# A change to a kernel

A Trainium2 kernel in raw Bass. Each change is traced through the code before it is run; then its result is given, and at the end why.

## The inputs

From the reference program:

~~~python
kernel_name = 'mk_audio_tower_d1_tok_audfeat256_r4_ce6d4f'
~~~

The reference program's inputs, by name, type and shape:

~~~text
x: float32 [8, 750, 64]
L0_tok_W_qry: float32 [64, 64]
L0_tok_W_key: float32 [64, 64]
L0_tok_v: float32 [64]
L0_tok_b: float32 [64]
L0_attn_q_weight: float32 [64, 64]
L0_ffn_gate_w: float32 [64, 16]
L0_ffn_gate_b: float32 [16]
L0_ffn_w1: float32 [16, 64, 128]
L0_ffn_w2: float32 [16, 64, 128]
L0_ffn_w3: float32 [16, 128, 64]
~~~

## The kernel

This version passes the check below. Parts that the changes do not touch are left out, as marked.

~~~python
from contextlib import ExitStack
import concourse.bass as bass
from concourse import mybir
F32 = mybir.dt.float32
F32R = mybir.dt.float32r
ALU = mybir.AluOpType
ACT = mybir.ActivationFunctionType
AX = mybir.AxisListType
NB, L, C = 8, 750, 64
WIN = 9
NW = L - WIN + 1
TW, NT = 108, 7
TL = NW - (NT - 1) * TW
KW = TW + WIN - 1
NPAIR = NB // 2
NWP = NT * TW
HALF = NW // 2
NQ = 372
BK = 4 * TW
SEG = 84
QW = 764
KXW = SEG * WIN
E, HID = 16, 128
TOK = NB * NW
CH, NCH = 496, 12
TOKP = CH * NCH
C_HALF = 4
YT = CH // 4
GB = NB // 2
NPE = E // 2
BIG = 3.0e38
AHEAD, DMA_AHEAD = 1, 16
def tile_n(t):
    return TW if t < NT - 1 else TL
def build(nc, x, wq_tok, wk_tok, v_tok, b_tok, q_weight, gate_w, gate_b, w1, w2, w3, out):
    ctx = ExitStack()
    place = [16512]
    def at(name, shape, dt=F32, offset=None):
        size = 4
        for n in shape[1:]:
            size *= n
        if offset is None:
            offset = place[0]
            place[0] += (size + 31) // 32 * 32
        return nc.alloc_sbuf_tensor_at(name, list(shape), dt, offset=offset)
# ... lines 46 to 60 left out
    w_f = [at(f"w{k}_f", [128, E * HID]) for k in (1, 2)]
    w_hi = [at(f"w{k}_hi", [128, E, HID], F32R) for k in (1, 2)]
    w_lo = [at(f"w{k}_lo", [128, E, HID], F32R) for k in (1, 2)]
# ... lines 64 to 68 left out
    x_t = at("x_t", [128, 2, L])
# ... lines 70 to 91 left out
    o_t = at("o_t", [C, NWP])
    assert place[0] <= t_base
    bn_c = at("bn_c", [TW, NT, C])
    assert place[0] <= a_end
    place[0] = t_base
    x3 = at("x3", [128, TOKP], F32R)
# ... lines 98 to 109 left out
    d_t = at("d_t", [NT * E, NB, TW])
    assert place[0] <= t_end
    place[0] = a_base
    sil = [at(f"sil{k}", [HID, CH]) for k in range(2)]
# ... lines 114 to 118 left out
    h2_c = at("h2_c", [YT, 4, C])
    fin = at("fin", [YT, 4, C])
    assert place[0] <= tail_base
    h2_d = nc.dram_tensor("h2_d", [TOKP, C], F32).ap()
    dt_d = nc.dram_tensor("dt_d", [E, TOKP], F32).ap()
    ps = ctx.enter_context(nc.psum_tensor("ps", [128, 8, 512], F32))
    def sem(name):
        return ctx.enter_context(nc.semaphore(name))
    tok_loaded, w_loaded, pool_const, dve_const, act_const = (
        sem(n) for n in ("tok_loaded", "w_loaded", "pool_const", "dve_const", "act_const"))
    sums_read = sem("sums_read")
    w_split = sem("w_split")
    x_loaded = [sem(f"x_loaded{p}") for p in range(NPAIR)]
    xt_ps, xt_sb, q_ps, q_sb, k_ps, k_sb = (sem(n) for n in ("xt_ps", "xt_sb", "q_ps", "q_sb", "k_ps", "k_sb"))
    sum_done, tanh_done, sc_ps, sc_sb, sct_ps, wt_copied = (
        sem(n) for n in ("sum_done", "tanh_done", "sc_ps", "sc_sb", "sct_ps", "wt_copied"))
    shifted, exp_done, wt_ready, band_ready, bt_ps = (
        sem(n) for n in ("shifted", "exp_done", "wt_ready", "band_ready", "bt_ps"))
    bt_sb, h_ps, h_sb = (sem(n) for n in ("bt_sb", "h_ps", "h_sb"))
    mean_ready, sq_ready, var_ready, rstd_ready, xn_ready = (
        sem(n) for n in ("mean_ready", "sq_ready", "var_ready", "rstd_ready", "xn_ready"))
    xs_loaded, kt_ps, khi_sb, klo_sb, qq_ps, qhi_sb, qlo_sb = (
        sem(n) for n in ("xs_loaded", "kt_ps", "khi_sb", "klo_sb", "qq_ps", "qhi_sb", "qlo_sb"))
    s_ps, sig_done, av_done, o_sb, ot_ps, h2_ready, h2_stored = (
        sem(n) for n in ("s_ps", "sig_done", "av_done", "o_sb", "ot_ps", "h2_ready", "h2_stored"))
    mean2, sq2, var2, rstd2, xn2_ready, x2t_ps, x2hi_sb, x2_ready, x3_stored = (
        sem(n) for n in ("mean2", "sq2", "var2", "rstd2", "xn2_ready", "x2t_ps", "x2hi_sb", "x2_ready", "x3_stored"))
    gate_ps, gate_sb, b_init, routed, rw_ready, disp_ready, dt_ps, dt_sb, dt_stored = (
        sem(n) for n in ("gate_ps", "gate_sb", "b_init", "routed", "rw_ready", "disp_ready", "dt_ps", "dt_sb",
                         "dt_stored"))
    pad_stored = sem("pad_stored")
    h_ready, sil_done, prod_done, out_done, scale_done, add_done, y_done, fin_done = (
        sem(n) for n in ("h_ready", "sil_done", "prod_done", "out_done", "scale_done", "add_done", "y_done",
                         "fin_done"))
    db_loaded = [sem(f"db_loaded{k}") for k in range(4)]
    h2_loaded, out_stored = sem("h2_loaded"), sem("out_stored")
    dve_step, pool_step = sem("dve_step"), sem("pool_step")
    out_rows = out.rearrange("b n c -> (b n) c")
    N_TOK_LOADS, N_W_LOADS = 2 * 2 + 2, 2 * 5 + 2
    block = ctx.enter_context(nc.Block())
    @block.sync
    def _(sp):
# ... lines 161 to 167 left out
        def load(dst, src):
            sp.dma_start(dst, src).then_inc(w_loaded, 16)
        for half in halves:
            load(qw_f[half, 0:C], q_weight)
            load(qw_f[half, C:128], q_weight)
            load(gw_f[half, :], gate_w)
            for w, dst in ((w1, w_f[0]), (w2, w_f[1])):
                load(dst[half, :].rearrange("d (e h) -> d e h", h=HID), w.rearrange("e d h -> d e h"))
        load(gb_row[:], gate_b.rearrange("(a e) -> a e", a=1).broadcast_to([TW, E]))
        load(w3_s[:], w3.rearrange("e h o -> h e o"))
        def stage_in(b, par):
            sp.wait_ge(xs_loaded, b * 32)
            for k in range(2):
                sp.dma_start(xs[par][:, :, k, :], xn_all[:, bass.ds(b, 1), :, :].rearrange("p a t c -> p (a t) c")
                             ).then_inc(xs_loaded, 16)
        def store_h2(b):
            sp.wait_ge(h2_ready, b + 1)
            rows = h2_d[bass.ds(b * NW, (NT - 1) * TW), :].rearrange("(t p) c -> p t c", p=TW)
            sp.dma_start(rows, h2_s[:, 0:NT - 1, :]).then_inc(h2_stored, 16)
            sp.dma_start(h2_d[bass.ds(b * NW + (NT - 1) * TW, TL), :], h2_s[0:TL, NT - 1, :]).then_inc(h2_stored, 16)
        def store_x3(b):
            sp.wait_ge(x2_ready, b + 1)
            sp.dma_start(x3[:, bass.ds(b * NW, NW)].bitcast(F32), x2_s[:, 0:NW].bitcast(F32)).then_inc(x3_stored, 16)
        def step(b, par, more, tail, lag):
            if lag:
                store_x3(b - 2)
            if tail:
                store_h2(b - 1)
            if more:
                sp.wait_ge(av_done, (b + 1) * NT)
                stage_in(b + 2, par)
        sp.wait_ge(sums_read, 1)
        sp.wait_ge(xn_ready, 1)
        sp.wait_ge(xt_sb, NPAIR)
        sp.wait_ge(k_ps, NPAIR)
        stage_in(0, 0)
        stage_in(1, 1)
        sp.wait_ge(xn_ready, NPAIR)
        sp.wait_ge(b_init, 1)
        sp.dma_start(h2_d[TOK:TOKP, :], zrow[0:TOKP - TOK, :]).then_inc(pad_stored, 16)
        sp.dma_start(dt_d[:, TOK:TOKP], zrow[:, 0:TOKP - TOK]).then_inc(pad_stored, 16)
        step(0, 0, True, False, False)
        step(1, 1, True, True, False)
        with sp.Fori(0, 2) as i:
            step(i * 2 + 2, 0, True, True, True)
            step(i * 2 + 3, 1, True, True, True)
        step(6, 0, False, True, True)
        step(7, 1, False, True, True)
        def store_dt(g):
            sp.wait_ge(dt_sb, g + 1)
            for b in range(g * GB, (g + 1) * GB):
                rows = bass.AP(dt_d.tensor, dt_d.offset + b * NW, [[TW, NT - 1], [TOKP, E], [1, TW]])
                sp.dma_start(rows, d_t[0:(NT - 1) * E, b, :]).then_inc(dt_stored, 16)
                sp.dma_start(dt_d[:, b * NW + (NT - 1) * TW:(b + 1) * NW],
                             d_t[(NT - 1) * E:NT * E, b, 0:TL]).then_inc(dt_stored, 16)
        def load_db(c, p):
            src = dt_d[2 * p:2 * p + 2, bass.ds(c * CH, CH)].unsqueeze(1).broadcast_to([2, C, CH])
            sp.dma_start(db[p % 4][:], src).then_inc(db_loaded[p % 4], 16)
        def load_h2(c):
            rows = h2_d[bass.ds(c * CH, CH), :].rearrange("(j p) c -> p j c", p=YT)
            sp.dma_start(h2_c[:, :, :], rows).then_inc(h2_loaded, 16)
        def chunk(c, late=False):
            for p in range(NPE):
                sp.wait_ge(scale_done, c * NPE + p - 3)
                load_db(c, p)
                if late and p == 4:
                    store_dt(1)
                if p == 6:
                    sp.wait_ge(fin_done, c + AHEAD)
                    sp.dma_start(out_rows[bass.ds((c - 1) * CH, CH), :].rearrange("(j p) c -> p j c", p=YT),
                                 fin[:, :, :]).then_inc(out_stored, 16)
                    load_h2(c)
# ... lines 240 to 270 left out
    def _(pool):
# ... lines 272 to 292 left out
        nc.gpsimd.affine_select(out=band[:], in_=band[:], compare_op=ALU.is_ge, fill=0.0, base=WIN - 1,
                                pattern=[[-1, 13 * WIN]], channel_multiplier=1).then_inc(pool_const, 1)
        def norm_a(p):
            h = h_all[:, bass.ds(p * 2, 2), :, :].rearrange("q b t c -> q (b t) c")
            pool.wait_ge(mean_ready, p + 1)
            nc.gpsimd.tensor_tensor(ln_c[:], h, ln_s[:, 0, :].unsqueeze(2).broadcast_to([TW, 2 * NT, C]),
                                    ALU.subtract).then_inc(pool_step, 1)
            pool.wait_ge(pool_step, p + 1)
            nc.gpsimd.tensor_tensor(ln_sq[:], ln_c[:], ln_c[:], ALU.mult).then_inc(sq_ready, 1)
        def bands(p):
            pool.wait_ge(wt_ready, p + 1)
            if p:
                pool.wait_ge(bt_ps, p * 4)
            m = band[:].rearrange("q (u r) -> q u r", r=WIN).unsqueeze(1).broadcast_to([TW, NT, 13, WIN])
            for b in range(2):
                f = wt[:, b, :, :].unsqueeze(2).broadcast_to([TW, NT, 13, WIN])
                nc.gpsimd.tensor_tensor(band_a[:, b * NT:(b + 1) * NT, :].rearrange("q n (u r) -> q n u r", r=WIN),
                                        f, m, ALU.mult).then_inc(band_ready, 1)
        def rstd_a(p):
            pool.wait_ge(var_ready, p + 1)
            nc.gpsimd.tensor_tensor(ln_s[:, 3, :], ln_s[:, 2, :], neg_half[:], ALU.pow).then_inc(rstd_ready, 1)
        for p in range(NPAIR):
            bands(p)
            if p > 1:
                rstd_a(p - 2)
            if p > 0:
                norm_a(p - 1)
        rstd_a(NPAIR - 2)
        norm_a(NPAIR - 1)
        rstd_a(NPAIR - 1)
        def centre(b):
            pool.wait_ge(mean2, b + 1)
            nc.gpsimd.tensor_tensor(bn_c[:], h2_s[:], bn_s[:, 0, :].unsqueeze(2).broadcast_to([TW, NT, C]),
                                    ALU.subtract).then_inc(pool_step, 1)
            pool.wait_ge(pool_step, b + NPAIR + 1)
            nc.gpsimd.tensor_tensor(bn_sq[:], bn_c[:], bn_c[:], ALU.mult).then_inc(sq2, 1)
        def normed(b):
            pool.wait_ge(var2, b + 1)
            nc.gpsimd.tensor_tensor(bn_s[:, 3, :], bn_s[:, 2, :], neg_half[:, 0:NT], ALU.pow).then_inc(rstd2, 1)
            pool.wait_ge(rstd2, b + 1)
            pool.wait_ge(x2t_ps, b + AHEAD)
            nc.gpsimd.tensor_tensor(xn2[:], bn_c[:].unsqueeze(2).broadcast_to([TW, NT, 2, C]),
                                    bn_s[:, 3, :].unsqueeze(2).unsqueeze(3).broadcast_to([TW, NT, 2, C]),
                                    ALU.mult).then_inc(xn2_ready, 1)
# ... lines 337 to 339 left out
        def chunk(c, first):
            for p in range(1, NPE):
                pool.wait_ge(scale_done, c * NPE + p + 1)
                pool.wait_ge(add_done, c * 7 + p - 1)
                if p < NPE - 1:
                    nc.gpsimd.tensor_tensor(acc[:], acc[:], res[p % 2][:], ALU.add).then_inc(add_done, 1)
                else:
                    if not first:
                        pool.wait_ge(y_done, c)
                    nc.gpsimd.tensor_tensor(acc_f[:], acc[:], res[p % 2][:], ALU.add).then_inc(add_done, 1)
# ... lines 350 to 357 left out
    def _(act):
        def twice(v):
            return v.rearrange("(a p b) -> a p b", a=1, b=1).broadcast_to([2, C, 1])
        halves = (slice(0, C), slice(C, 128))
        act.dma_start(b_col[:], twice(b_tok)).then_inc(tok_loaded, 16)
        act.dma_start(v_col[:], twice(v_tok)).then_inc(tok_loaded, 16)
        act.wait_ge(pool_const, 2)
        for half in halves:
            act.dma_start(wq_bd[half, half], wq_tok).then_inc(tok_loaded, 16)
            act.dma_start(wk_bd[half, half], wk_tok).then_inc(tok_loaded, 16)
        def tokens_out(p):
            act.wait_ge(xt_ps, p + 1)
            if p >= 2:
                act.wait_ge(k_ps, p - 1)
            bank = 6 * (p % 2)
            act.copy(x_t[:, p % 2, 0:BK], ps[:, bank, 0:BK])
            act.copy(x_t[:, p % 2, BK:L], ps[:, bank + 1, 0:L - BK]).then_inc(xt_sb, 1)
        def projected(p):
            act.wait_ge(q_ps, p + 1)
            if p == 0:
                act.wait_ge(tok_loaded, N_TOK_LOADS * 16)
            nc.scalar.activation(qb[:, p, 8:8 + NW].rearrange("q (h n) -> q h n", h=2), ps[:, 2:4, 0:HALF],
                                 ACT.Identity, bias=b_col[:]).then_inc(q_sb, 1)
            act.wait_ge(k_ps, p + 1)
            act.copy(kx[:, p, 0:L].rearrange("q (h n) -> q h n", h=2), ps[:, 4:6, 0:L // 2]).then_inc(k_sb, 1)
        def exps(p):
            act.wait_ge(shifted, p + 1)
            nc.scalar.activation(wt[:], wt[:], ACT.Exp).then_inc(exp_done, 1)
        def tanhs(p, i):
            act.wait_ge(sum_done, p * 3 + i + 1)
            v = th[:, p % 2, :].rearrange("q (r n) -> q r n", n=QW)[:, 3 * i:3 * i + 3, 8:8 + NW]
            nc.scalar.activation(v, v, ACT.Tanh).then_inc(tanh_done, 1)
        def scores_out(p):
            act.wait_ge(sc_ps, p + 1)
            if p:
                act.wait_ge(sct_ps, p)
            act.copy(sc_s[:, 0:NW].rearrange("q (h n) -> q h n", h=2), ps[0:96, 0:2, 0:HALF]).then_inc(sc_sb, 1)
        def bands_out(p):
            for b in range(2):
                for k in range(2):
                    n = 4 - k
                    act.wait_ge(bt_ps, p * 4 + 2 * b + k + 1)
                    last = act.copy(band_t[:, 7 * b + 4 * k:7 * b + 4 * k + n, :].rearrange("q t n -> q (t n)"),
                                    ps[0:KW, 4 + 2 * b + k, 0:n * TW])
            last.then_inc(bt_sb, 1)
        def sums_out(p):
            act.wait_ge(h_ps, p + 1)
            act.copy(h_all[:, 2 * p:2 * p + 2, :, :].rearrange("q b t c -> q b (t c)"),
                     ps[0:TW, 4:6, 0:NT * C]).then_inc(h_sb, 1)
        tokens_out(0)
        tokens_out(1)
        projected(0)
        tokens_out(2)
        projected(1)
        tanhs(0, 0)
        tokens_out(3)
        projected(2)
        tanhs(0, 1)
        projected(3)
        tanhs(0, 2)
        for p in range(NPAIR):
            more = p + 1 < NPAIR
            if p > 0:
                exps(p - 1)
            if more:
                tanhs(p + 1, 0)
            if p > 1:
                sums_out(p - 2)
            if more:
                tanhs(p + 1, 1)
            scores_out(p)
            if p > 0:
                bands_out(p - 1)
            if more:
                tanhs(p + 1, 2)
            if p == 1:
                act.wait_ge(w_loaded, N_W_LOADS * 16)
                act.copy(qw_r[:], qw_f[:]).then_inc(act_const, 1)
                act.copy(gw_r[:, 0, :], gw_f[:]).then_inc(act_const, 1)
                for k in range(2):
                    act.copy(w_hi[k][:].rearrange("d e h -> d (e h)"), w_f[k][:]).then_inc(act_const, 1)
        exps(NPAIR - 1)
        sums_out(NPAIR - 2)
        def key_hi(b, par, bank=4):
            act.wait_ge(kt_ps, b + 1)
            act.copy(k_hi[par][:, 0:BK], ps[:, bank, 0:BK])
            act.copy(k_hi[par][:, BK:NW], ps[:, bank + 1, 0:NW - BK]).then_inc(khi_sb, 1)
        def query_hi(b, par, bank=4):
            act.wait_ge(qq_ps, b + 1)
            act.copy(q_s[par][:].rearrange("q (h n) -> q h n", h=2), ps[:, bank:bank + 2, 0:NQ]).then_inc(qhi_sb, 1)
        def sigmoid(b, par, j, tail):
            n = (par + j) % 2
            act.wait_ge(s_ps, b * NT + j + 1)
            if j >= 2 or tail:
                act.wait_ge(av_done, b * NT + j - 1)
            nc.scalar.activation(att[n][0:tile_n(j)], ps[0:tile_n(j), 2 * n:2 * n + 2, 0:NQ],
                                 ACT.Sigmoid).then_inc(sig_done, 1)
        def x2_hi(b, bank=4):
            act.wait_ge(x2t_ps, b + 1 + AHEAD)
            act.wait_ge(x3_stored, b * 16 + DMA_AHEAD)
            act.wait_ge(gate_ps, b + AHEAD)
            act.copy(x2_s[:, 0:BK], ps[:, bank, 0:BK])
            act.copy(x2_s[:, BK:NW], ps[:, bank + 1, 0:NW - BK]).then_inc(x2hi_sb, 1)
        def dispatch_weights(g):
            act.wait_ge(routed, g + 1)
            nc.scalar.activation(r_w[:, 0, :], r_m[:, 2, :], ACT.Sigmoid, scale=-1.0)
            nc.scalar.activation(r_w[:, 1, :], r_m[:, 2, :], ACT.Sigmoid).then_inc(rw_ready, 1)
        def dispatch_out(g, bank):
            act.wait_ge(dt_ps, g + 1)
            act.copy(d_t[:, g * GB:(g + 1) * GB, :].rearrange("q b n -> q (b n)"), ps[0:NT * E, bank, 0:BK]
                     ).then_inc(dt_sb, 1)
        def step(b, par, prep, tail, lag):
            sigmoid(b, par, 0, tail)
            sigmoid(b, par, 1, tail)
            if lag:
                x2_hi(b - 2)
            sigmoid(b, par, 2, tail)
            sigmoid(b, par, 3, tail)
            if prep:
                key_hi(b + 1, 1 - par)
            else:
                dispatch_weights(0)
            sigmoid(b, par, 4, tail)
            sigmoid(b, par, 5, tail)
            if prep:
                query_hi(b + 1, 1 - par)
            sigmoid(b, par, 6, tail)
            if not prep:
                dispatch_out(0, 4)
        act.wait_ge(sums_read, 1)
# ... lines 488 to 490 left out
        sums_out(NPAIR - 1)
        step(0, 0, True, False, False)
        step(1, 1, True, True, False)
        with act.Fori(0, 2) as i:
            step(i * 2 + 2, 0, True, True, True)
            step(i * 2 + 3, 1, True, True, True)
        step(6, 0, True, True, True)
        step(7, 1, False, True, True)
        def silu(c, e, first):
            act.wait_ge(h_ready, c * E + e + 1)
            if not (first and e < 2):
                act.wait_ge(prod_done, c * E + e - 1)
            nc.scalar.activation(sil[e % 2][:], ps[:, e % 2, 0:CH], ACT.Silu).then_inc(sil_done, 1)
# ... lines 504 to 515 left out
                silu(c, e, False)
                if e == 3:
                    dispatch_out(1, 7)
        with act.Fori(3, NCH) as c:
            for e in range(E):
                silu(c, e, False)
    @block.tensor
    def _(pe):
        pe.wait_ge(pool_const, 11)
        def tokens_t(p):
            pe.wait_ge(x_loaded[p], 64)
            if p >= 2:
                pe.wait_ge(xt_sb, p - 1)
            for t in range(NT):
                n = TW if t < NT - 1 else L - t * TW
                bank, o = divmod(t, 4)
                last = nc.tensor.transpose(ps[:, 6 * (p % 2) + bank, o * TW:o * TW + n],
                                           xk[0:n, p, t, :, :].rearrange("q b c -> q (b c)"), ident[0:n, 0:n])
            last.then_inc(xt_ps, 1)
        def project_in(p):
            if p == 0:
                pe.wait_ge(tok_loaded, N_TOK_LOADS * 16)
            pe.wait_ge(xt_sb, p + 1)
            if p >= 1:
                pe.wait_ge(q_sb, p)
            for h in range(2):
                last = nc.tensor.matmul(ps[:, 2 + h, 0:HALF], wq_bd[:],
                                        x_t[:, p % 2, 4 + h * HALF:4 + (h + 1) * HALF], start=True, stop=True)
            last.then_inc(q_ps, 1)
            if p >= 1:
                pe.wait_ge(k_sb, p)
            for h in range(2):
                last = nc.tensor.matmul(ps[:, 4 + h, 0:L // 2], wk_bd[:],
                                        x_t[:, p % 2, h * (L // 2):(h + 1) * (L // 2)], start=True, stop=True)
            last.then_inc(k_ps, 1)
        tokens_t(0)
        for p in range(NPAIR):
            if p + 1 < NPAIR:
                tokens_t(p + 1)
            project_in(p)
        pe.wait_ge(q_sb, NPAIR)
        pe.wait_ge(k_sb, NPAIR)
        def token_scores(p, i):
            pe.wait_ge(tanh_done, p * 3 + i + 1)
            if i == 0 and p:
                pe.wait_ge(sc_sb, p)
            src = th[:, p % 2, :].rearrange("q (r n) -> q r n", n=QW)
            for h in range(2):
                for g in range(3):
                    last = nc.tensor.matmul(
                        ps[32 * g:32 * g + 32, h, 0:HALF], v_sel[:, i, :],
                        src[:, 3 * i + g, 8 + h * HALF:8 + (h + 1) * HALF], start=(i == 0), stop=(i == 2))
            if i == 2:
                last.then_inc(sc_ps, 1)
        def scores_t(p):
            pe.wait_ge(sc_sb, p + 1)
            if p:
                pe.wait_ge(wt_copied, p)
            for t in range(NT):
                bank, o = divmod(t, 4)
                last = nc.tensor.transpose(ps[0:TW, 2 + bank, o * 96:o * 96 + 96], sc_s[:, t * TW:(t + 1) * TW],
                                           ident[0:96, 0:96])
            last.then_inc(sct_ps, 1)
        def bands_t(p):
            if p:
                pe.wait_ge(h_sb, p)
            for b in range(2):
                pe.wait_ge(band_ready, 2 * p + b + 1)
                for k in range(2):
                    for t in range(4 * k, min(4 * k + 4, NT)):
                        o = t % 4
                        last = nc.tensor.transpose(ps[0:KW, 4 + 2 * b + k, o * TW:(o + 1) * TW],
                                                   band_a[:, b * NT + t, 0:KW], ident[0:TW, 0:TW])
                    last.then_inc(bt_ps, 1)
        def window_sums(p):
            pe.wait_ge(bt_sb, p + 1)
            for b in range(2):
                for t in range(NT):
                    k = tile_n(t) + WIN - 1
                    last = nc.tensor.matmul(ps[0:TW, 4 + b, t * C:(t + 1) * C], band_t[0:k, b * NT + t, :],
                                            xk[0:k, p, t, b, :], start=True, stop=True)
            last.then_inc(h_ps, 1)
        pe.wait_ge(dve_const, 3)
        for p in range(NPAIR):
            token_scores(p, 0)
            if p > 0:
                scores_t(p - 1)
            token_scores(p, 1)
            if p > 1:
                window_sums(p - 2)
            token_scores(p, 2)
            if p > 0:
                bands_t(p - 1)
        scores_t(NPAIR - 1)
        window_sums(NPAIR - 2)
        def key_t(b, par, lag=False, first=4):
            if lag:
                pe.wait_ge(x2_ready, b - 2)
            pe.wait_ge(xs_loaded, (b + 1) * 32)
            for t in range(NT):
                n = tile_n(t)
                bank, o = divmod(t, 4)
                last = nc.tensor.transpose(ps[:, first + bank, o * TW:o * TW + n],
                                           xs[par][0:n, t, :, :].rearrange("q k c -> q (k c)"), ident[0:n, 0:n])
            last.then_inc(kt_ps, 1)
        def query(b, par, first=4):
            pe.wait_ge(klo_sb, b + 1)
            for h in range(2):
                cols = slice(h * NQ, (h + 1) * NQ)
                nc.tensor.matmul(ps[:, first + h, 0:NQ], qw_r[:], k_hi[par][:, cols], start=True, stop=False)
                last = nc.tensor.matmul(ps[:, first + h, 0:NQ], qw_r[:], k_lo[par][:, cols], start=False, stop=True)
            last.then_inc(qq_ps, 1)
        def scores(b, par, j):
            n = (par + j) % 2
            m = tile_n(j)
            if j == 0:
                pe.wait_ge(qlo_sb, b + 1)
            for h in range(2):
                cols = slice(h * NQ, (h + 1) * NQ)
                for part in (k_hi, k_lo):
                    last = nc.tensor.matmul(ps[0:m, 2 * n + h, 0:NQ], part[par][:, j * TW:j * TW + m],
                                            q_s[par][:, cols], start=part is k_hi, stop=part is k_lo)
            last.then_inc(s_ps, 1)
        def values(b, par, j):
            n = (par + j) % 2
            m = tile_n(j)
            pe.wait_ge(sig_done, b * NT + j + 1)
            if j == 0:
                pe.wait_ge(o_sb, b)
            for h in range(2):
                last = nc.tensor.matmul(ps[h * C:(h + 1) * C, 6, 0:NQ], xs[par][0:m, j, 0, :], att[n][0:m, h, :],
                                        start=(j == 0), stop=(j == NT - 1))
            last.then_inc(av_done, 1)
        def back_waits(b, lag):
            if lag:
                pe.wait_ge(gate_sb, b - 1 + AHEAD)
            pe.wait_ge(o_sb, b + 1)
        def back(b):
            for t in range(NT):
                last = nc.tensor.transpose(ps[0:TW, 7, t * C:(t + 1) * C], o_t[:, t * TW:(t + 1) * TW],
                                           ident[0:C, 0:C])
            last.then_inc(ot_ps, 1)
        def norm_t(b, first=4):
            pe.wait_ge(xn2_ready, b + 1)
            if first == 6:
                pe.wait_ge(o_sb, NB)
                pe.wait_ge(gate_sb, b + AHEAD)
            for t in range(NT):
                n = tile_n(t)
                bank, o = divmod(t, 4)
                last = nc.tensor.transpose(ps[:, first + bank, o * TW:o * TW + n],
                                           xn2[0:n, t, :, :].rearrange("q k c -> q (k c)"), ident[0:n, 0:n])
            last.then_inc(x2t_ps, 1)
        def gates(b, lag=False):
            if lag:
                pe.wait_ge(h2_ready, b + 2)
            pe.wait_ge(x2_ready, b + 1)
            for t in range(NT):
                last = nc.tensor.matmul(ps[0:TW, 7, t * 2 * E:(t + 1) * 2 * E], x2_s[:, t * TW:(t + 1) * TW],
                                        gw_r[:].rearrange("d k e -> d (k e)"), start=True, stop=True)
            last.then_inc(gate_ps, 1)
        def dispatch_t(g, bank):
            pe.wait_ge(disp_ready, g + 1)
            for b in range(GB):
                last = nc.tensor.transpose(ps[0:NT * E, bank, b * TW:(b + 1) * TW],
                                           logit[:, g * GB + b, :, :].rearrange("q t e -> q (t e)"),
                                           ident[0:TW, 0:TW])
            last.then_inc(dt_ps, 1)
        def step(b, par, prep, tail, lag):
            scores(b, par, 0)
            scores(b, par, 1)
            if lag:
                norm_t(b - 2)
            values(b, par, 0)
            if tail:
                back_waits(b - 1, lag)
            scores(b, par, 2)
            if tail:
                back(b - 1)
            values(b, par, 1)
            scores(b, par, 3)
            if prep:
                key_t(b + 1, 1 - par, lag)
            values(b, par, 2)
            scores(b, par, 4)
            values(b, par, 3)
            scores(b, par, 5)
            if prep:
                query(b + 1, 1 - par)
            values(b, par, 4)
            scores(b, par, 6)
            if lag:
                gates(b - 2, True)
            values(b, par, 5)
            if not prep:
                pe.wait_ge(x2_ready, NB - 2)
                dispatch_t(0, 4)
            values(b, par, 6)
        key_t(0, 0, first=0)
        bands_t(NPAIR - 1)
        pe.wait_ge(act_const, 4)
        pe.wait_ge(dve_const, 4)
        query(0, 0, 0)
        window_sums(NPAIR - 1)
        pe.wait_ge(h_sb, NPAIR)
        step(0, 0, True, False, False)
        step(1, 1, True, True, False)
# ... lines 723 to 726 left out
        step(7, 1, False, True, True)
        pe.wait_ge(w_split, 1)
        def expert(c, e, first):
            k = e % 2
            if not (first and e < 2):
                pe.wait_ge(prod_done, c * E + e - 1)
            xc = x3[:, bass.ds(c * CH, CH)]
            for j in range(2):
                nc.tensor.matmul(ps[:, 2 * j + k, 0:CH], w_hi[j][:, e, :], xc, start=True, stop=False)
                last = nc.tensor.matmul(ps[:, 2 * j + k, 0:CH], w_lo[j][:, e, :], xc, start=False, stop=True)
            last.then_inc(h_ready, 1)
        def project(c, p, first):
            pe.wait_ge(prod_done, c * E + 2 * p + 2)
            if not (first and p < 2):
                pe.wait_ge(scale_done, c * NPE + p - 1)
            for k in range(2):
                e = 2 * p + k
                last = nc.tensor.matmul(ps[k * C:(k + 1) * C, 4 + p % 2, 0:CH], w3_s[:, e, :], prod[e % 4][:],
                                        start=True, stop=True)
            last.then_inc(out_done, 1)
        def collect(c):
            pe.wait_ge(add_done, c * 7 + 7)
            pe.wait_ge(fin_done, c + AHEAD)
            for j in range(4):
                last = nc.tensor.matmul(ps[0:YT, 6, j * C:(j + 1) * C], acc_f[:, j * YT:(j + 1) * YT], stack2[:],
                                        start=True, stop=True)
            last.then_inc(y_done, 1)
        def chunk(c, first=False, late=0):
            for p in range(NPE):
# ... lines 756 to 771 left out
                if p > 0:
                    project(c, p - 1, first)
                elif not first:
                    project(c - 1, NPE - 1, False)
                if p == 2 and not first:
                    collect(c - 1)
        chunk(0, first=True)
# ... lines 779 to 791 left out
    def _(dve):
        steps = [0]
        class Chain:
            def __init__(self, base):
                self.base, self.n = base, 0
            def link(self, ins):
                self.n += 1
                ins.then_inc(dve_step, 1)
                dve.wait_ge(dve_step, self.base + self.n)
        tt, ts = nc.vector.tensor_tensor, nc.vector.tensor_scalar
        nc.vector.memset(qb[:, :, 0:8], 0.0)
        nc.vector.memset(qb[:, :, 8 + NW:QW], 0.0)
        nc.vector.memset(kx[:, :, L:KXW], 0.0)
        nc.vector.memset(sc_s[:, NW:NWP], 0.0)
        nc.vector.memset(v_sel[:], 0.0).then_inc(dve_const, 1)
        for e in range(E):
            last = nc.vector.memset(rank[:, e:e + 1], float(E - e))
        last.then_inc(dve_const, 1)
        dve.wait_ge(dve_const, 2)
        dve.wait_ge(tok_loaded, N_TOK_LOADS * 16)
        for k in range(2):
            for i in range(3):
                last = nc.vector.tensor_copy(v_sel[k * C:(k + 1) * C, i, 3 * k + i:3 * k + i + 1],
                                             v_col[k * C:(k + 1) * C, :])
        last.then_inc(dve_const, 1)
        def sums(p, i):
            if i == 0:
                dve.wait_ge(q_sb, p + 1)
                dve.wait_ge(k_sb, p + 1)
            for g in range(3):
                r, o = 3 * g + i, (3 * i + g) * QW
                dst = th[:, p % 2, o + r:o + r + KXW].rearrange("q (s w) -> q s w", w=WIN)
                q = qb[:, p, r:r + KXW].rearrange("q (s w) -> q s w", w=WIN)
                k = kx[:, p, :].rearrange("q (s w) -> q s w", w=WIN)[:, :, r:r + 1]
                last = tt(dst, q, k.broadcast_to([128, SEG, WIN]), ALU.add)
            last.then_inc(sum_done, 1)
        def softmax_top(p):
            dve.wait_ge(sct_ps, p + 1)
            if p:
                dve.wait_ge(band_ready, 2 * p)
            for b in range(2):
                for k in range(2):
                    n = 4 - k
                    src = ps[0:TW, 2 + k, 0:n * 96].rearrange("q (t g i) -> q t g i", t=n, g=3)
                    last = nc.vector.tensor_copy(
                        wt[:, b, 4 * k:4 * k + n, :].rearrange("q t (g i) -> q t g i", g=3),
                        src[:, :, :, 3 * b:3 * b + 3])
            last.then_inc(wt_copied, 1)
            dve.wait_ge(wt_copied, p + 1)
            chain.link(nc.vector.tensor_reduce(wt_max[:], wt_rows, AX.X, ALU.max))
            tt(wt_rows, wt_rows, wt_max[:].unsqueeze(2).broadcast_to([TW, 2 * NT, WIN]), ALU.subtract
               ).then_inc(shifted, 1)
        def softmax_end(p):
            dve.wait_ge(exp_done, p + 1)
            chain.link(nc.vector.tensor_reduce(wt_sum[:], wt_rows, AX.X, ALU.add))
            chain.link(nc.vector.reciprocal(wt_sum[:], wt_sum[:]))
            tt(wt_rows, wt_rows, wt_sum[:].unsqueeze(2).broadcast_to([TW, 2 * NT, WIN]), ALU.mult
               ).then_inc(wt_ready, 1)
        def mean_a(p):
            dve.wait_ge(h_sb, p + 1)
            h = h_all[:, 2 * p:2 * p + 2, :, :].rearrange("q b t c -> q (b t) c")
            chain.link(nc.vector.tensor_reduce(ln_s[:, 1, :], h, AX.X, ALU.add))
            ts(ln_s[:, 0, :], ln_s[:, 1, :], 1.0 / C, None, ALU.mult).then_inc(mean_ready, 1)
        def var_a(p):
            dve.wait_ge(sq_ready, p + 1)
            chain.link(nc.vector.tensor_reduce(ln_s[:, 1, :], ln_sq[:], AX.X, ALU.add))
            ts(ln_s[:, 2, :], ln_s[:, 1, :], 1.0 / C, 1e-5, ALU.mult, ALU.add).then_inc(var_ready, 1)
        def normed_a(p):
            dve.wait_ge(rstd_ready, p + 1)
            tt(xn_all[:, 2 * p:2 * p + 2, :, :].rearrange("q b t c -> q (b t) c"), ln_c[:],
               ln_s[:, 3, :].unsqueeze(2).broadcast_to([TW, 2 * NT, C]), ALU.mult).then_inc(xn_ready, 1)
        wt_rows = wt[:].rearrange("q b t r -> q (b t) r")
        chain = Chain(0)
        for i in range(3):
            sums(0, i)
        for p in range(NPAIR):
            more = p + 1 < NPAIR
            if p > 0:
                softmax_top(p - 1)
                softmax_end(p - 1)
            if more and p > 0:
                dve.wait_ge(sc_ps, p)
            if more:
                sums(p + 1, 0)
            if p > 2:
                var_a(p - 3)
            if more:
                sums(p + 1, 1)
            if p > 2:
                normed_a(p - 3)
            if p > 1:
                mean_a(p - 2)
            if more:
                sums(p + 1, 2)
            if p == NPAIR - 2:
                dve.wait_ge(act_const, 4)
                tt(qw_r[C:128, :], qw_f[C:128, :], qw_r[C:128, :].bitcast(F32), ALU.subtract)
                tt(gw_r[:, 1, :], gw_f[:], gw_r[:, 0, :].bitcast(F32), ALU.subtract).then_inc(dve_const, 1)
                dve.wait_ge(sum_done, NPAIR * 3)
                for par in range(2):
                    nc.vector.memset(k_hi[par][:, NW:NWP].bitcast(F32), 0.0)
                    last = nc.vector.memset(k_lo[par][:, NW:NWP].bitcast(F32), 0.0)
                last.then_inc(sums_read, 1)
        softmax_top(NPAIR - 1)
        softmax_end(NPAIR - 1)
        var_a(NPAIR - 3)
        normed_a(NPAIR - 3)
        mean_a(NPAIR - 2)
        def pads():
            nc.vector.memset(x2_s[:, NW:NWP].bitcast(F32), 0.0)
            nc.vector.memset(x3[:, TOK:TOKP].bitcast(F32), 0.0)
            nc.vector.memset(zrow[:], 0.0)
            nc.vector.memset(o_t[:, NW:NWP], 0.0).then_inc(b_init, 1)
        def key_lo(b, par, bank=4):
            dve.wait_ge(khi_sb, b + 1)
            tt(k_lo[par][:, 0:BK], ps[:, bank, 0:BK], k_hi[par][:, 0:BK].bitcast(F32), ALU.subtract)
            tt(k_lo[par][:, BK:NW], ps[:, bank + 1, 0:NW - BK], k_hi[par][:, BK:NW].bitcast(F32), ALU.subtract
               ).then_inc(klo_sb, 1)
        def query_lo(b, par, bank=4):
            dve.wait_ge(qhi_sb, b + 1)
            low = q_s[par][C:128, :].rearrange("q (h n) -> q h n", h=2)
            tt(low, ps[C:128, bank:bank + 2, 0:NQ], low.bitcast(F32), ALU.subtract).then_inc(qlo_sb, 1)
        def attended(b):
            dve.wait_ge(av_done, (b + 1) * NT)
            dve.wait_ge(ot_ps, b + AHEAD)
            nc.vector.tensor_copy(o_t[:, 0:NQ], ps[0:C, 6, 0:NQ])
            nc.vector.tensor_copy(o_t[:, NQ:NW], ps[C:128, 6, 0:NW - NQ]).then_inc(o_sb, 1)
        def residual(b, chain):
            dve.wait_ge(ot_ps, b + 1 + AHEAD)
            dve.wait_ge(h2_stored, b * 32 + DMA_AHEAD)
            tt(h2_s[:], ps[0:TW, 7, 0:NT * C].rearrange("q (t c) -> q t c", c=C),
               h_all[:, bass.ds(b, 1), :, :].rearrange("q a t c -> q (a t) c"), ALU.add).then_inc(h2_ready, 1)
            dve.wait_ge(h2_ready, b + 1)
            chain.link(nc.vector.tensor_reduce(bn_s[:, 1, :], h2_s[:], AX.X, ALU.add))
            ts(bn_s[:, 0, :], bn_s[:, 1, :], 1.0 / C, None, ALU.mult).then_inc(mean2, 1)
        def variance(b, chain):
            dve.wait_ge(sq2, b + 1)
            chain.link(nc.vector.tensor_reduce(bn_s[:, 1, :], bn_sq[:], AX.X, ALU.add))
            ts(bn_s[:, 2, :], bn_s[:, 1, :], 1.0 / C, 1e-5, ALU.mult, ALU.add).then_inc(var2, 1)
        def x2_lo(b, bank=4):
            dve.wait_ge(x2hi_sb, b + 1)
            tt(x2_s[C:128, 0:BK], ps[C:128, bank, 0:BK], x2_s[C:128, 0:BK].bitcast(F32), ALU.subtract)
            tt(x2_s[C:128, BK:NW], ps[C:128, bank + 1, 0:NW - BK], x2_s[C:128, BK:NW].bitcast(F32), ALU.subtract
               ).then_inc(x2_ready, 1)
        def logits(b, chain):
            lg = logit[:, bass.ds(b, 1), :, :].rearrange("q a t e -> q (a t) e")
            dve.wait_ge(gate_ps, b + 1 + AHEAD)
            parts = ps[0:TW, 7, 0:NT * 2 * E].rearrange("q (t k e) -> q k t e", k=2, e=E)
            chain.link(tt(lg, parts[:, 0], gb_row[:].unsqueeze(1).broadcast_to([TW, NT, E]), ALU.add))
            tt(lg, parts[:, 1], lg, ALU.add).then_inc(gate_sb, 1)
        def route(g, part, chain):
            over = lambda v: v.unsqueeze(2).broadcast_to([TW, GB * NT, E])
            lg = logit[:, g * GB:(g + 1) * GB, :, :].rearrange("q b t e -> q (b t) e")
            rk = rank[:].unsqueeze(1).broadcast_to([TW, GB * NT, E])
            if part == 0:
                chain.link(nc.vector.tensor_reduce(r_m[:, 0, :], lg, AX.X, ALU.max))
                chain.link(tt(lg, lg, over(r_m[:, 0, :]), ALU.subtract))
                chain.link(nc.vector.scalar_tensor_tensor(r_b[:], lg, 0.0, rk, ALU.is_equal, ALU.mult))
            elif part == 1:
                chain.link(nc.vector.tensor_reduce(r_m[:, 1, :], r_b[:], AX.X, ALU.max))
                chain.link(tt(r_b[:], r_b[:], over(r_m[:, 1, :]), ALU.is_equal))
                chain.link(nc.vector.scalar_tensor_tensor(r_a[:], r_b[:], -BIG, lg, ALU.mult, ALU.add))
            elif part == 2:
                chain.link(nc.vector.tensor_reduce(r_m[:, 2, :], r_a[:], AX.X, ALU.max))
                chain.link(tt(r_a[:], r_a[:], over(r_m[:, 2, :]), ALU.is_equal))
                chain.link(tt(r_a[:], r_a[:], rk, ALU.mult))
            else:
                chain.link(nc.vector.tensor_reduce(r_m[:, 3, :], r_a[:], AX.X, ALU.max))
                tt(r_a[:], r_a[:], over(r_m[:, 3, :]), ALU.is_equal).then_inc(routed, 1)
        def dispatch(g, chain):
            dve.wait_ge(rw_ready, g + 1)
            dve.wait_ge(routed, g + 1)
            over = lambda v: v.unsqueeze(2).broadcast_to([TW, GB * NT, E])
            tt(r_b[:], r_b[:], over(r_w[:, 0, :]), ALU.mult)
            chain.link(tt(r_a[:], r_a[:], over(r_w[:, 1, :]), ALU.mult))
            tt(logit[:, g * GB:(g + 1) * GB, :, :].rearrange("q b t e -> q (b t) e"), r_b[:], r_a[:], ALU.add
               ).then_inc(disp_ready, 1)
        TAIL_LINKS, B_LINKS = 2, 3
        b_first = NPAIR * 5
        def step(b, par, prep, tail, lag, chain=None):
            if chain is None:
                chain = Chain(b_first if not lag else (b - 2) * B_LINKS + b_first + TAIL_LINKS)
                routing = False
            else:
                routing = True
            if tail:
                attended(b - 1)
            if routing and not prep:
                route(0, 3, chain)
            if lag:
                x2_lo(b - 2)
            if tail:
                residual(b - 1, chain)
            if routing and prep:
                dve.wait_ge(gate_sb, GB + AHEAD)
                route(0, 0, chain)
            if prep:
                key_lo(b + 1, 1 - par)
            if tail:
                variance(b - 1, chain)
            if routing and prep:
                route(0, 1, chain)
            if routing and not prep:
                dispatch(0, chain)
            if prep:
                query_lo(b + 1, 1 - par)
            if lag:
                logits(b - 2, chain)
            if routing and prep:
                route(0, 2, chain)
        key_lo(0, 0, 0)
        query_lo(0, 0, 0)
        var_a(NPAIR - 2)
        normed_a(NPAIR - 2)
        mean_a(NPAIR - 1)
        pads()
        key_lo(1, 1)
        var_a(NPAIR - 1)
        query_lo(1, 1)
        normed_a(NPAIR - 1)
        for k in range(2):
            last = tt(w_lo[k][:].rearrange("d e h -> d (e h)"), w_f[k][:],
                      w_hi[k][:].rearrange("d e h -> d (e h)").bitcast(F32), ALU.subtract)
        last.then_inc(w_split, 1)
        assert chain.n == b_first
        step(1, 1, True, True, False)
        with dve.Fori(0, 2) as i:
            step(i * 2 + 2, 0, True, True, True)
            step(i * 2 + 3, 1, True, True, True)
        chain = Chain(b_first + TAIL_LINKS + 4 * B_LINKS)
        step(6, 0, True, True, True, chain)
        step(7, 1, False, True, True, chain)
        attended(NB - 1)
        def product(c, e, first):
            dve.wait_ge(sil_done, c * E + e + 1)
            if not (first and e < 4):
                dve.wait_ge(out_done, c * NPE + e // 2 - 1)
            tt(prod[e % 4][:], sil[e % 2][:], ps[:, 2 + e % 2, 0:CH], ALU.mult).then_inc(prod_done, 1)
        def scale(c, p, first):
            dve.wait_ge(out_done, c * NPE + p + 1)
            dve.wait_ge(db_loaded[p % 4], (c * 2 + p // 4 + 1) * 16)
            if p >= 3:
                dve.wait_ge(add_done, c * 7 + p - 2)
            elif not first:
                dve.wait_ge(add_done, c * 7)
            dst = acc if p == 0 else res[p % 2]
            tt(dst[:], ps[:, 4 + p % 2, 0:CH], db[p % 4][:], ALU.mult).then_inc(scale_done, 1)
        def finish(c, first):
            dve.wait_ge(y_done, c + 1)
            dve.wait_ge(h2_loaded, (c + 1) * 16)
            if not first:
                dve.wait_ge(out_stored, c * 16 + DMA_AHEAD)
            tt(fin[:], ps[0:YT, 6, 0:4 * C].rearrange("q (j c) -> q j c", c=C), h2_c[:], ALU.add
               ).then_inc(fin_done, 1)
        def chunk(c, first=False, late=False):
            for p in range(NPE):
                product(c, 2 * p, first)
                product(c, 2 * p + 1, first)
                if p > 0:
                    scale(c, p - 1, first)
                elif not first:
                    scale(c - 1, NPE - 1, False)
                if first and p == 1:
# ... lines 1055 to 1057 left out
                if first and p == 3:
                    residual(NB - 1, chain)
                if first and p == 5:
                    variance(NB - 1, chain)
                if late and p == 0:
                    x2_lo(NB - 1, 6)
# ... lines 1064 to 1068 left out
                if late and p == 7:
                    dispatch(1, chain)
                if p == 3 and not first:
                    finish(c - 1, False)
        chunk(0, first=True)
# ... lines 1074 to 1079 left out
_INS = ["x", "L0_tok_W_qry", "L0_tok_W_key", "L0_tok_v", "L0_tok_b", "L0_attn_q_weight", "L0_ffn_gate_w",
        "L0_ffn_gate_b", "L0_ffn_w1", "L0_ffn_w2", "L0_ffn_w3"]
def kernel(**inputs):
# ... lines 1083 to 1088 left out
    for name in _INS:
        a = _np.ascontiguousarray(inputs[name])
        arrays[f"in_{name}"] = a
        args.append(nc.dram_tensor(f"in_{name}", a.shape, _mybir.dt.from_np(a.dtype), kind="ExternalInput").ap())
    out = nc.dram_tensor("out_0", (NB, NW, C), _mybir.dt.float32, kind="ExternalOutput").ap()
# ... lines 1094 to 1097 left out
~~~

## The check

Each version is built for the chip and then run in the instruction-level simulator with its race detector on. The run must end, and the outputs must be finite and agree with the reference within bounds. A version can fail by a data race, a semaphore race, a deadlock, NaN or inf, wrong values, a read of memory that it has not written, or a refusal by the build. The simulator fills memory that was never written with NaN and refuses most reads of bytes that still belong to an earlier tile.

## Change 1, to the kernel above

~~~diff
--- before.py
+++ after.py
@@ -314,12 +314,11 @@
         for p in range(NPAIR):
             bands(p)
             if p > 1:
+                norm_a(p - 2)
                 rstd_a(p - 2)
-            if p > 0:
-                norm_a(p - 1)
-        rstd_a(NPAIR - 2)
-        norm_a(NPAIR - 1)
-        rstd_a(NPAIR - 1)
+        for p in range(NPAIR - 2, NPAIR):
+            norm_a(p)
+            rstd_a(p)
         def centre(b):
             pool.wait_ge(mean2, b + 1)
             nc.gpsimd.tensor_tensor(bn_c[:], h2_s[:], bn_s[:, 0, :].unsqueeze(2).broadcast_to([TW, NT, C]),
@@ -367,8 +366,7 @@
             act.dma_start(wk_bd[half, half], wk_tok).then_inc(tok_loaded, 16)
         def tokens_out(p):
             act.wait_ge(xt_ps, p + 1)
-            if p >= 2:
-                act.wait_ge(k_ps, p - 1)
+            act.wait_ge(k_ps, p - 1)
             bank = 6 * (p % 2)
             act.copy(x_t[:, p % 2, 0:BK], ps[:, bank, 0:BK])
             act.copy(x_t[:, p % 2, BK:L], ps[:, bank + 1, 0:L - BK]).then_inc(xt_sb, 1)
@@ -404,8 +402,6 @@
             act.wait_ge(h_ps, p + 1)
             act.copy(h_all[:, 2 * p:2 * p + 2, :, :].rearrange("q b t c -> q b (t c)"),
                      ps[0:TW, 4:6, 0:NT * C]).then_inc(h_sb, 1)
-        tokens_out(0)
-        tokens_out(1)
         projected(0)
         tokens_out(2)
         projected(1)
@@ -419,6 +415,9 @@
             more = p + 1 < NPAIR
             if p > 0:
                 exps(p - 1)
+            if not more:
+                for k in range(2):
+                    act.copy(w_hi[k][:].rearrange("d e h -> d (e h)"), w_f[k][:]).then_inc(act_const, 1)
             if more:
                 tanhs(p + 1, 0)
             if p > 1:
@@ -434,8 +433,6 @@
                 act.wait_ge(w_loaded, N_W_LOADS * 16)
                 act.copy(qw_r[:], qw_f[:]).then_inc(act_const, 1)
                 act.copy(gw_r[:, 0, :], gw_f[:]).then_inc(act_const, 1)
-                for k in range(2):
-                    act.copy(w_hi[k][:].rearrange("d e h -> d (e h)"), w_f[k][:]).then_inc(act_const, 1)
         exps(NPAIR - 1)
         sums_out(NPAIR - 2)
         def key_hi(b, par, bank=4):
@@ -549,7 +546,9 @@
                                         x_t[:, p % 2, h * (L // 2):(h + 1) * (L // 2)], start=True, stop=True)
             last.then_inc(k_ps, 1)
         tokens_t(0)
-        for p in range(NPAIR):
+        project_in(0)
+        tokens_t(1)
+        for p in range(1, NPAIR):
             if p + 1 < NPAIR:
                 tokens_t(p + 1)
             project_in(p)
@@ -598,15 +597,13 @@
         pe.wait_ge(dve_const, 3)
         for p in range(NPAIR):
             token_scores(p, 0)
-            if p > 0:
-                scores_t(p - 1)
             token_scores(p, 1)
             if p > 1:
                 window_sums(p - 2)
             token_scores(p, 2)
             if p > 0:
                 bands_t(p - 1)
-        scores_t(NPAIR - 1)
+            scores_t(p)
         window_sums(NPAIR - 2)
         def key_t(b, par, lag=False, first=4):
             if lag:
@@ -807,6 +804,10 @@
         for e in range(E):
             last = nc.vector.memset(rank[:, e:e + 1], float(E - e))
         last.then_inc(dve_const, 1)
+        for p in range(2):
+            dve.wait_ge(xt_ps, p + 1)
+            nc.vector.tensor_copy(x_t[:, p, 0:BK], ps[:, 6 * p, 0:BK])
+            nc.vector.tensor_copy(x_t[:, p, BK:L], ps[:, 6 * p + 1, 0:L - BK]).then_inc(xt_sb, 1)
         dve.wait_ge(dve_const, 2)
         dve.wait_ge(tok_loaded, N_TOK_LOADS * 16)
         for k in range(2):
@@ -866,13 +867,13 @@
             sums(0, i)
         for p in range(NPAIR):
             more = p + 1 < NPAIR
-            if p > 0:
-                softmax_top(p - 1)
-                softmax_end(p - 1)
             if more and p > 0:
                 dve.wait_ge(sc_ps, p)
             if more:
                 sums(p + 1, 0)
+            if p > 0:
+                softmax_top(p - 1)
+                softmax_end(p - 1)
             if p > 2:
                 var_a(p - 3)
             if more:
@@ -884,7 +885,7 @@
             if more:
                 sums(p + 1, 2)
             if p == NPAIR - 2:
-                dve.wait_ge(act_const, 4)
+                dve.wait_ge(act_const, 2)
                 tt(qw_r[C:128, :], qw_f[C:128, :], qw_r[C:128, :].bitcast(F32), ALU.subtract)
                 tt(gw_r[:, 1, :], gw_f[:], gw_r[:, 0, :].bitcast(F32), ALU.subtract).then_inc(dve_const, 1)
                 dve.wait_ge(sum_done, NPAIR * 3)
@@ -894,9 +895,6 @@
                 last.then_inc(sums_read, 1)
         softmax_top(NPAIR - 1)
         softmax_end(NPAIR - 1)
-        var_a(NPAIR - 3)
-        normed_a(NPAIR - 3)
-        mean_a(NPAIR - 2)
         def pads():
             nc.vector.memset(x2_s[:, NW:NWP].bitcast(F32), 0.0)
             nc.vector.memset(x3[:, TOK:TOKP].bitcast(F32), 0.0)
@@ -970,7 +968,7 @@
         b_first = NPAIR * 5
         def step(b, par, prep, tail, lag, chain=None):
             if chain is None:
-                chain = Chain(b_first if not lag else (b - 2) * B_LINKS + b_first + TAIL_LINKS)
+                chain = Chain((b - 2) * B_LINKS + b_first + TAIL_LINKS)
                 routing = False
             else:
                 routing = True
@@ -999,22 +997,33 @@
                 logits(b - 2, chain)
             if routing and prep:
                 route(0, 2, chain)
+        def w_low(k):
+            return tt(w_lo[k][:].rearrange("d e h -> d (e h)"), w_f[k][:],
+                      w_hi[k][:].rearrange("d e h -> d (e h)").bitcast(F32), ALU.subtract)
+        dve.wait_ge(act_const, 4)
         key_lo(0, 0, 0)
         query_lo(0, 0, 0)
+        var_a(NPAIR - 3)
+        w_low(0)
+        normed_a(NPAIR - 3)
+        mean_a(NPAIR - 2)
+        dve.wait_ge(h_sb, NPAIR)
+        pads()
+        w_low(1).then_inc(w_split, 1)
+        key_lo(1, 1)
         var_a(NPAIR - 2)
+        query_lo(1, 1)
         normed_a(NPAIR - 2)
         mean_a(NPAIR - 1)
-        pads()
-        key_lo(1, 1)
+        attended(0)
         var_a(NPAIR - 1)
-        query_lo(1, 1)
+        assert chain.n == b_first
+        chain = Chain(b_first)
+        residual(0, chain)
+        key_lo(2, 0)
         normed_a(NPAIR - 1)
-        for k in range(2):
-            last = tt(w_lo[k][:].rearrange("d e h -> d (e h)"), w_f[k][:],
-                      w_hi[k][:].rearrange("d e h -> d (e h)").bitcast(F32), ALU.subtract)
-        last.then_inc(w_split, 1)
-        assert chain.n == b_first
-        step(1, 1, True, True, False)
+        query_lo(2, 0)
+        variance(0, chain)
         with dve.Fori(0, 2) as i:
             step(i * 2 + 2, 0, True, True, True)
             step(i * 2 + 3, 1, True, True, True)
~~~

### Trace

1. Hunks in order.
   - Pool: `norm_a`/`rstd_a` are regrouped per pair (`ln_c`, `ln_sq`, `ln_s`; `mean_ready`, `sq_ready`, `rstd_ready`).
   - ACT `tokens_out`: the `k_ps` wait is now unconditional.
   - ACT: `tokens_out(0)` and `tokens_out(1)` are removed.
   - ACT: the `w_hi` copies move from p == 1 to p == 3 (`act_const` 3 and 4).
   - PE: `project_in(0)` moves before `tokens_t(1)`.
   - PE: `scores_t(p)` moves to the end of its own trip (banks 2, 3).
   - DVE: copies banks 0, 1 and 6, 7 into `x_t` for p = 0, 1, incrementing `xt_sb`.
   - DVE loop: `sums(p+1, 0)` goes before the softmax; the `act_const` wait drops to 2.
   - DVE: three calls leave the loop's end; `step` drops a base case.
   - DVE: the tail before `Fori` is rewritten, with step 1 unrolled and mixed with `var_a`, `normed_a`, `mean_a` and `w_low`.

2. Pool order. Trip 2 is `bands(2)`, `norm_a(0)`, `rstd_a(0)`; trip 3 does the same for pair 1. `bands(2)` needs `wt_ready` 3, which comes from `softmax_end(2)` in DVE trip 3, ahead of `var_a(0)` in that trip. `var_a(0)` then waits `sq_ready` 1 from `norm_a(0)`. No cycle. `norm_a(1)` overwrites `ln_c` only after `mean_ready` 2, and `mean_a(1)` follows `normed_a(0)` on DVE, which closes the reuse of `ln_c`.

3. ACT `tokens_out` now runs for p = 2, 3 only, so its wait takes the values 1 and 2, as before.

4. `x_t` on DVE. Copy p = 0 waits `xt_ps` 1 and reads banks 0, 1; copy p = 1 waits `xt_ps` 2 and reads banks 6, 7. VectorE may read PSUM, and the written range of `x_t` is the one ACT used to write. Is `xt_sb` still ordered? Values 1 and 2 now come from DVE, 3 and 4 from ACT. ACT's `tokens_out(2)` waits only `k_ps` 1 and `xt_ps` 3. PE reaches `xt_ps` 3 through `tokens_t(2)`, whose wait is `xt_sb` 1. Nothing there waits for DVE's second copy.

5. So DVE p = 0 followed by ACT p = 2 could bring `xt_sb` to 2, and `project_in(1)`, with `pe.wait_ge(xt_sb, p + 1)`, could read `x_t[:, 1]` before DVE has written it. On an ordinary schedule DVE's second copy comes first, because ACT must also pass `projected(0)` and `tokens_t(2)`. This remains an open semaphore hazard, a wait that two engines' increments can meet.

6. `w_hi` move. `w_loaded` was waited at p == 1 on the same queue, before the copies at p == 3. The readers `qw_r` and `gw_r` need `act_const` 2, which is still their count. The `w_low` calls and PE's `query(0)` sit behind `act_const` 4. Closed.

7. PE loop. Trip 1 reaches `bands_t(0)`, which needs `band_ready` 1, then `wt_ready` 1, then `softmax_end(0)` in DVE trip 1. That softmax needs `sct_ps` 1, given by `scores_t(0)` at the end of PE trip 0. `sums(2, 0)`, now ahead of it, needs `sc_ps` 1 and `q_sb` 3; ACT runs `projected(2)` before its loop. Trip 3's `bands_t(2)` waits `h_sb` 2 from `sums_out(1)` in ACT trip 3. No cycle.

8. DVE tail, first part. `key_lo(0)` waits `khi_sb` 1; its ACT lines 488 to 490 are left out. SP's `stage_in(0)` and `stage_in(1)` wait `xn_ready` 1, set by `normed_a(0)` in DVE trip 3, and raise `xs_loaded` to 64. The added `h_sb` 4 wait stands before `pads()`, replacing the one formerly implied by `mean_a(NPAIR - 1)`. `key_lo(1, 1)` needs `key_t(1)`, which needs `xs_loaded` 64. Available.

9. Chain count: softmax 3, mean 1 and var 1 per pair, times four, is 20 = `b_first`. Pair 3's `mean_a` and `var_a` both precede the assert, so it holds.

10. DVE tail, second part, in order: `attended(0)`, `var_a(3)`, `residual(0, chain)`, `key_lo(2, 0)`, `normed_a(3)`, `query_lo(2, 0)`. Does `key_lo(2, 0)` depend on `normed_a(3)`?
    - `key_lo(2, 0)`: `dve.wait_ge(khi_sb, b + 1)`, value 3.
    - The third `khi_sb` is ACT `key_hi(2)` in `step(1)`, after `act.wait_ge(kt_ps, b + 1)`, value 3.
    - The third `kt_ps` is PE `key_t(2)` in `step(1)`, after `pe.wait_ge(xs_loaded, (b + 1) * 32)`, value 96.
    - `xs_loaded` passes 64 only by `stage_in(2)`, called from SP `step(0, 0, True, False, False)`.
    - Ahead of that call SP has `sp.wait_ge(xn_ready, NPAIR)`, value 4.
    - `xn_ready` rises once per `normed_a`. Pairs 0, 1, 2 give 3; the fourth is `normed_a(3)`, behind `key_lo(2, 0)` on DVE.

11. Could another increment break this cycle? In the printed code `xn_ready` is raised only in `normed_a`, and `xs_loaded` only in `stage_in`, two DMAs of 16 per call. Bytes of pair 1 for b = 2 are ready, but SP's wait is on all four pairs. In the old order `normed_a(NPAIR - 1)` stood before `step(1, ...)` and so before `key_lo(2, 0)`. SP is not touched by the diff. The cycle SP, PE, ACT, DVE, SP holds on every schedule.

12. Remaining places. `variance(0)` after `query_lo(2, 0)` needs `sq2` 1 from Pool `centre(0)`, which follows `rstd_a(3)`; `var_a(3)` has already run. `Chain((b - 2) * B_LINKS + ...)` serves only b = 2 to 5, and two links (residual and variance) precede it, matching `TAIL_LINKS`. Chunk code is partly left out and its printed part is unaffected.

13. Weighing. Two faults stand. The shared `xt_sb` comes earlier in the program, but a wrongly met wait there needs DVE's copy to lag behind ACT. The wait on `xn_ready` 4 cannot be met on any schedule: DVE stops in `key_lo(2, 0)` and SP never issues `stage_in(2)`. The forecast is a hang, with a semaphore race report on `xt_sb` as the main alternative.

Verdict before the run: it deadlocks (chance of passing: 3 in 100).

### Result

The version failed with a semaphore race.

~~~text
SemaphoreRace: PE (I-1337) waits for semaphore $112 xt_sb >= 2, which can be met by DVE (I-2942) (incremented it to 2) and also by Activation (I-692) (incremented it to 3): on hardware the wait may pass after either.
~~~

## Trying a fix

Step 5 found this: PE I-1337 is `project_in(1)` waiting for `xt_sb` >= 2, DVE I-2942 is the second copy, Activation I-692 is `tokens_out(2)`. A repair must order Activation after DVE's count of 2. The independent cycle of step 10 is mended too.

~~~diff
--- before.py
+++ after.py
@@ -368,4 +368,5 @@
             act.wait_ge(xt_ps, p + 1)
             act.wait_ge(k_ps, p - 1)
+            act.wait_ge(xt_sb, 2)
             bank = 6 * (p % 2)
             act.copy(x_t[:, p % 2, 0:BK], ps[:, bank, 0:BK])
@@ -1020,7 +1021,7 @@
         assert chain.n == b_first
         chain = Chain(b_first)
+        normed_a(NPAIR - 1)
         residual(0, chain)
         key_lo(2, 0)
-        normed_a(NPAIR - 1)
         query_lo(2, 0)
         variance(0, chain)
~~~

Only DVE can bring `xt_sb` to 2 before Activation's first increment, and DVE's copies wait for nothing from `tokens_out`. With `normed_a(NPAIR - 1)` first, `xn_ready` reaches 4 before `key_lo(2, 0)`, and Pool's `rstd_a(3)` needs only counts already given. Link counts stay 20 and 2. The remaining risk is a buffer overlap in the left-out allocations, or a race the first report hid; a pass is likelier. Chance of passing: 80 in 100.

The patched version passed the check.

The race report is gone and no fault that it hid appeared; the patched version was not run on a chip. The patch cures both faults, though no run tested the moved `normed_a(NPAIR - 1)` alone. The word "must" before the patch is too strict: giving DVE's two copies a semaphore of their own, with PE's waits for them moved to it, would also be safe by the rule. ACT gives up starting `tokens_out(2)` before DVE's second copy. Standing ahead of `residual(0, chain)` too, the moved call adds more order than the cycle needs. That the waiting PE instruction is `project_in(1)` is likely, since `tokens_t(3)` also waits for 2.

## Why change 1 failed

An increment that a wait did not count but that could also meet it is safe only when it is ordered after the wait, or after the increments that the wait counted. In the original kernel ACT alone made these increments, in queue order. The cycle has its own rule: a wait cannot be met when its last increment stands behind it. The original order kept `normed_a(NPAIR - 1)` ahead of `step(1, ...)`.

A chip could be harmed (not run): the Trainium skill's architecture page says engines synchronise only through semaphores, so `project_in(1)` could read `x_t[:, 1]` before DVE writes it.

The trace in hindsight. Steps 4 and 5 found the fault; step 13 misjudged it. It set the race aside because "a wrongly met wait there needs DVE's copy to lag behind ACT", and ranked the later hang first. That assumed the checker judges the schedule that happens. The check has a race detector, and step 4 had already shown that nothing orders `tokens_out(2)` after DVE's second copy. `project_in(1)` also stands far ahead of `key_lo(2, 0)`, so the race is met first. Step 5 overlooked that `tokens_t(3)` also waits for 2 and could overwrite banks 6 and 7 before DVE has read them; the added ACT wait covers that place too.

The cycle of steps 10 and 11 recounts correctly, but no run reported it. The patched version lacks it, because `normed_a(NPAIR - 1)` now precedes `key_lo(2, 0)`.

To carry over. When a change moves some increments of a counted semaphore to another engine, check for each wait that every increment it does not count but that could also meet it is ordered after the wait or after the increments it counts; if not, expect a semaphore race even when usual timing hides it.
